# A change to a kernel

A Trainium2 kernel in raw Bass. Each change is traced through the code before it is run; then its result is given, and at the end why.

## The inputs

From the reference program:

~~~python
kernel_name = 'mk_flamingo_gated_d4_seqx_r8_8ae23c'
~~~

The reference program's inputs, by name, type and shape:

~~~text
x: float32 [128, 64, 128]
ctx_1024: float32 [128, 64, 128]
mask_BxS_ik0: int32 [128, 64]
mask_Bx1xSxS2_ik1: int32 [128, 1, 64, 64]
mask_BxS2_ik1: int32 [128, 64]
g_xattn: float32 [4]
g_ffn: float32 [4]
L0_xattn_igate_w: float32 [8, 384]
L0_xattn_igate_b: float32 [8]
L0_xattn_fgate_w: float32 [8, 384]
L0_xattn_fgate_b: float32 [8]
L0_xattn_norm_w: float32 [128]
L0_ffn_w1_w: float32 [512, 128]
L0_ffn_w1_s: float32 [512]
L0_ffn_w2_w: float32 [512, 128]
L0_ffn_w2_s: float32 [512]
L0_ffn_h1_w: float32 [512, 512]
L0_ffn_h1_s: float32 [512]
L0_ffn_h2_w: float32 [512, 512]
L0_ffn_h2_s: float32 [512]
L0_ffn_w3_w: float32 [128, 512]
L0_ffn_w3_s: float32 [128]
L1_xattn_wq: float32 [128, 128]
L1_xattn_bq: float32 [128]
L1_xattn_wk: float32 [128, 128]
L1_xattn_bk: float32 [128]
L1_xattn_wv: float32 [128, 128]
L1_xattn_bv: float32 [128]
L1_xattn_wo: float32 [128, 128]
L1_xattn_bo: float32 [128]
L1_ffn_w_gate: float32 [384, 128]
L1_ffn_w_up: float32 [384, 128]
L1_ffn_w_down: float32 [128, 384]
L2_xattn_W_out: float32 [128, 128]
L2_xattn_b_out: float32 [128]
L2_ffn_Wg: float32 [8, 128, 128]
L2_ffn_Wu: float32 [8, 128, 128]
L2_ffn_Wd: float32 [8, 128, 128]
L2_ffn_Wr: float32 [128, 8]
L2_ffn_temperature: float32 [1]
L3_xattn_Wq_w: float32 [128, 128]
L3_xattn_Wq_b: float32 [128]
L3_xattn_Wk_w: float32 [128, 128]
L3_xattn_Wk_b: float32 [128]
L3_ffn_wqkv: float32 [2, 128, 1536]
L3_ffn_q_scale: float32 [2, 64]
L3_ffn_k_scale: float32 [2, 64]
L3_ffn_wo: float32 [2, 512, 128]
L3_ffn_ln_g: float32 [2, 128]
L3_ffn_ln_b: float32 [2, 128]
L3_ffn_w1: float32 [2, 128, 682]
L3_ffn_b1: float32 [2, 682]
L3_ffn_w2: float32 [2, 341, 128]
L3_ffn_b2: float32 [2, 128]
~~~

## The kernel

This version passes the check below. Parts that the changes do not touch are left out, as marked.

~~~python
from contextlib import ExitStack
import numpy as np
import concourse.bass as bass
from concourse import mybir
F32 = mybir.dt.float32
BF16 = mybir.dt.bfloat16
I32 = mybir.dt.int32
I16 = mybir.dt.int16
ALU = mybir.AluOpType
ACT = mybir.ActivationFunctionType
AX = mybir.AxisListType.X
P = 128
S = 64
NB = 128
NT = NB * S // P
PAIRS = NT // 2
CH = 512
# ... lines 18 to 21 left out
def past(n):
    return n + 1
class Stage:
# ... lines 25 to 33 left out
    def sb(self, name, shape, dt=F32):
        return self.stack.enter_context(self.nc.sbuf_tensor(f"{self.name}_{name}", list(shape), dt))
# ... lines 36 to 46 left out
def at(it, j, lag, work):
    pair, j = it + (j + lag) // 2, (j + lag) % 2
    if not isinstance(pair, int) or 0 <= pair < PAIRS:
        work(pair, j)
def steps(eng, step, ahead=1, behind=1):
    for it in range(-ahead, ahead):
        for j in range(2):
            step(it, j)
    with eng.Fori(ahead, PAIRS - ahead) as it:
        for j in range(2):
            step(it, j)
    for it in range(PAIRS - ahead, PAIRS + behind):
        for j in range(2):
            step(it, j)
# ... lines 61 to 90 left out
        step, rooted = st.sem("step"), st.sem("rooted")
# ... lines 92 to 110 left out
def normed(dve, m, dst, t, src=None):
    src = m.X if src is None else src
    return dve.tensor_scalar(dst, src[:, t, :], m.mean[:, bass.ds(t, 1)], m.rstd[:, bass.ds(t, 1)],
                             ALU.subtract, ALU.mult)
# ... lines 115 to 120 left out
def gated_memory(nc, m, d):
    H, W = 8, 16
    KW = H * S
    with Stage(nc, "gates") as st:
        wq, wk, wv = st.sb("wq", [P, 2 * H]), st.sb("wk", [P, 2 * H]), st.sb("wv", [P, 2 * H])
        bias, weights = st.sb("bias", [P, 2 * H]), st.sem("weights")
        xn, xnT, ctxT = st.two("xn", [P, P]), st.two("xnT", [P, P]), st.two("ctxT", [P, P])
        ctx_in, normed_x, turned, copied = (st.sem2(n) for n in ("ctx_in", "normed_x", "turned", "copied"))
# ... lines 129 to 174 left out
        step, logged, cum = st.sem("step"), st.sem("logged"), st.sem("cum")
# ... lines 176 to 197 left out
    with Stage(nc, "memory") as st:
        xn, qT, ctxT = st.two("xn", [P, P]), st.two("qT", [P, P]), st.two("ctxT", [P, P])
# ... lines 200 to 204 left out
        top, low, den = st.two("top", [P, H]), st.two("low", [P, H]), st.two("den", [P, H])
# ... lines 206 to 209 left out
        ctx_in, ctx2_in, normed_x, turned, copied = (e[n] for n in ("ctx_in", "ctx2_in", "normed_x", "turned", "copied"))
# ... lines 211 to 255 left out
                        dve.tensor_reduce(top[j][:], z, AX, ALU.max).then_inc(e["max_done"][j], 1)
# ... lines 257 to 338 left out
    with Stage(nc, "headnorm") as st:
        G = 8
# ... lines 341 to 344 left out
        step, root, added = st.counter("step"), st.counter("root"), st.counter("added")
# ... lines 346 to 387 left out
def feature_major(nc, m, name, dst, router=None):
    with Stage(nc, name) as st:
        xn, xnT = st.two("xn", [P, P]), st.two("xnT", [P, P])
        normed_x, turned, copied, placed = (st.sem2(n) for n in ("normed_x", "turned", "copied", "placed"))
# ... lines 392 to 436 left out
        last = dve.bn_stats(m.S6[:, first + k, :], m.X[:, first + k, :])
    return last
def l0_ffn(nc, m, d, own):
    F = 4
    xnT = own.enter_context(nc.sbuf_tensor("l0f_xnT", [P, NT, P], F32))
    feature_major(nc, m, "l0f_turn", xnT)
    with Stage(nc, "l0f") as st:
# ... lines 444 to 451 left out
        down, scaled_y, added = st.sem2("down"), st.sem2("scaled_y"), st.sem2("added")
# ... lines 453 to 524 left out
def l2_ffn(nc, m, d, own):
    E = 8
    LOWER, UPPER, CENTER = 0.5 - float(np.log(4.0 / 3.0)), 0.5, 1.0 / float(np.e)
    xnT = own.enter_context(nc.sbuf_tensor("l2f_xnT", [P, NT, P], F32))
    wr = own.enter_context(nc.sbuf_tensor("l2f_wr", [P, E], F32))
    mix = own.enter_context(nc.sbuf_tensor("l2f_mix", [P, NT, E], F32))
# ... lines 531 to 541 left out
    with Stage(nc, "route") as st:
        inh, w, fb, mask, dist = (st.sb(n, [P, NT, E]) for n in ("inh", "w", "fb", "mask", "dist"))
        above, equal = st.sb("above", [P, NT, E, E]), st.sb("equal", [P, NT, E, E])
        total, none, some = st.sb("total", [P, NT]), st.sb("none", [P, NT]), st.sb("some", [P, NT])
        flat = lambda x: x[:].rearrange("p t e -> p (t e)")
        step, exped = st.sem("step"), st.sem("exped")
        with nc.Block() as block:
            @block.vector
            def _(dve):
# ... lines 551 to 564 left out
                dve.wait_ge(exped, 3)
# ... lines 566 to 590 left out
            def _(act):
                act.wait_ge(step, 2)
                act.activation(inh[:], mix[:], ACT.Exp, scale=-1.0).then_inc(exped, 1)
                act.wait_ge(step, 8)
                act.activation(w[:], dist[:], ACT.Exp, scale=-10.0).then_inc(exped, 1)
                act.activation(fb[:], dist[:], ACT.Exp, scale=-1.0 / 0.3).then_inc(exped, 1)
    with Stage(nc, "l2f") as st:
# ... lines 598 to 600 left out
        up, silued, hidden, down, added = (st.sem2(n) for n in ("up", "silued", "hidden", "down", "added"))
        stats = st.sem("stats")
        bank = lambda j, e, n: (m.A, m.B)[e % 2][j][:, n * CH:n * CH + CH]
        with nc.Block() as block:
# ... lines 605 to 609 left out
            def _(pe):
                pe.wait_ge(loaded, 48)
                with pe.Fori(0, NCH // 2) as it:
                    for e in range(E + 1):
                        for j in range(2):
                            if e < E:
                                x = xnT[:, bass.ds(it * 8 + 4 * j, TPC), :]
                                if e == 0:
                                    pe.wait_ge(added[j], past(it * E * TPC))
                                if e >= 2:
                                    pe.wait_ge(added[j], past(it * E * TPC + (e - 1) * TPC))
# ... lines 621 to 639 left out
            def _(dve):
                with dve.Fori(0, NCH // 2) as it:
                    for e in range(E + 1):
# ... lines 643 to 647 left out
                        for j in range(2):
                            if e >= 1:
                                f = e - 1
                                dve.wait_ge(down[j], past(it * E + f + 1))
                                if f:
                                    dve.wait_ge(added[j], past(it * E * TPC + f * TPC))
                                for t in range(TPC):
                                    tile = it * 8 + 4 * j + t
                                    dve.scalar_tensor_tensor(
                                        m.X[:, tile, :], bank(j, f, 0)[:, t * P:t * P + P],
                                        mix[:, tile, f:f + 1], m.X[:, tile, :],
                                        ALU.mult, ALU.add).then_inc(added[j], 1)
                    for j in range(2):
                        dve.wait_ge(added[j], past(it * E * TPC + E * TPC))
# ... lines 662 to 664 left out
def attention16(nc, m, d, name, projected, gate_at):
    H, W = 16, 8
    E = H // 2
    G = E // 2
    n_pair = 2 * (W + 1)
    with Stage(nc, name) as st:
        wo, bo = st.sb("wo", [P, P]), st.sb("bo", [1, P])
        loads = [(wo[:], d[f"{name}_wo"]), (bo[:], d[f"{name}_bo"])]
        if projected:
            wq, wk, wv = st.sb("wq", [P, P]), st.sb("wk", [P, P]), st.sb("wv", [P, P])
            bq, bk, bv = st.sb("bq", [P, 1]), st.sb("bk", [P, 1]), st.sb("bv", [P, P])
# ... lines 676 to 680 left out
            xnT, kT = st.two("xnT", [P, P]), st.two("kT", [P, P])
# ... lines 682 to 686 left out
        xn, ctxT = st.two("xn", [P, P]), st.two("ctxT", [P, P])
# ... lines 688 to 690 left out
        prob, pT = st.two("prob", [P, H, S]), st.two("pT", [P, 2 * G, P])
        top, inv = st.two("top", [P, H]), st.two("inv", [P, H])
        o, oT = st.two("o", [P, P]), st.two("oT", [P, P])
        loaded, masked, ones_set = st.sem("loaded"), st.sem("masked"), st.sem("ones_set")
        (ctx_in, ctx2_in, normed_x, turned, copied, proj, k_set, q_set, spread, values, scored, max_done, shifted,
         exped, p_turned, p_copied, mixed, inverted, o_done, o_turned, o_copied, out_done, added) = (
            st.sem2(n) for n in ("ctx_in", "ctx2_in", "normed_x", "turned", "copied", "proj", "k_set", "q_set",
# ... lines 698 to 700 left out
        A, G0, F = [x[:] for x in m.A], [x[:, 0:CH] for x in m.B], [x[:, CH:2 * CH] for x in m.B]
        k_in = kT if projected else ctxT
        n_masked = 5 if projected else 3
        with nc.Block() as block:
            @block.sync
            def _(sp):
                for tile, src in loads:
                    sp.dma_start(tile, src).then_inc(loaded, 16)
                with sp.Fori(0, PAIRS) as it:
                    for j in range(2):
                        sp.wait_ge((proj if projected else spread)[j], past(it))
                        sp.dma_start(ctxT[j][:], d["ctxT"][it * 2 + j]).then_inc(ctx_in[j], 16)
# ... lines 713 to 718 left out
            def _(pool):
# ... lines 720 to 722 left out
                with pool.Fori(0, PAIRS) as it:
                    for j in range(2):
                        if projected:
                            pool.wait_ge(k_set[j], past(it + 1))
                        else:
                            pool.wait_ge(ctx_in[j], past(it * 16 + 16))
                        pool.wait_ge(scored[j], past(it))
# ... lines 730 to 733 left out
                        if not projected:
                            pool.wait_ge(ctx2_in[j], past(it * 32 + 32))
                            pool.wait_ge(mixed[j], past(it))
# ... lines 737 to 742 left out
            def _(dve):
                def norm_x(it, j):
                    dve.wait_ge(turned[j], past(it))
                    normed(dve, m, xn[j][:], it * 2 + j).then_inc(normed_x[j], 1)
                def keep_v(it, j):
                    dve.wait_ge(q_set[j], past(it + 1))
                    dve.wait_ge(mixed[j], past(it))
# ... lines 750 to 756 left out
                def shift(it, j):
                    s = per_head(A[j], H, S)
                    dve.wait_ge(scored[j], past(it + 1))
                    dve.tensor_reduce(top[j][:], s, AX, ALU.max).then_inc(max_done[j], 1)
                    dve.wait_ge(max_done[j], past(it + 1))
                    dve.wait_ge(p_turned[j], past(it))
                    dve.tensor_tensor(prob[j][:], s, spread_heads(top[j][:], S), ALU.subtract)\
                       .then_inc(shifted[j], 1)
                def outputs(it, j):
                    out = G0[j][:, 0:H * (W + 1)].rearrange("p (h w) -> p h w", h=H)
                    dve.wait_ge(mixed[j], past(it + 1))
                    dve.reciprocal(inv[j][:], out[:, :, W]).then_inc(inverted[j], 1)
                    dve.wait_ge(inverted[j], past(it + 1))
# ... lines 770 to 772 left out
                def update(it, j):
                    t = it * 2 + j
                    dve.wait_ge(out_done[j], past(it + 1))
                    dve.scalar_tensor_tensor(m.X[:, t, :], G0[j][:, P:2 * P],
                                             m.tanh_g[:, gate_at:gate_at + 1], m.X[:, t, :],
                                             ALU.mult, ALU.add).then_inc(added[j], 1)
                    dve.wait_ge(added[j], past(it + 1))
                    dve.bn_stats(m.S6[:, t, :], m.X[:, t, :])
# ... lines 781 to 792 left out
                def step(it, j):
                    at(it, j, 0, shift)
                    at(it, j, -2, update)
                    at(it, j, -1, outputs)
                    at(it, j, 2, norm_x)
                    if projected:
                        at(it, j, 1, keep_v)
                steps(dve, step)
            @block.scalar
            def _(act):
# ... lines 803 to 807 left out
                def copy_x(it, j):
                    act.wait_ge(turned[j], past(it + 1))
                    if projected:
                        act.wait_ge(proj[j], past(it))
                        act.copy(xnT[j][:], F[j][:, 0:P]).then_inc(copied[j], 1)
                    else:
                        act.wait_ge(scored[j], past(it))
                        keep_q(j, lambda dst, src, u: act.copy(dst, src)).then_inc(q_set[j], 1)
                def set_k(it, j):
                    act.wait_ge(turned[j], past(it + 1))
                    act.wait_ge(spread[j], past(it))
                    act.activation(kT[j][:], F[j][:, P:2 * P], ACT.Identity, bias=bk[:]).then_inc(k_set[j], 1)
                def set_q(it, j):
                    act.wait_ge(proj[j], past(it + 1))
                    act.wait_ge(scored[j], past(it))
                    keep_q(j, lambda dst, src, u: act.activation(dst, src, ACT.Identity, bias=bq[u * S:u * S + S]))\
                        .then_inc(q_set[j], 1)
                def exps(it, j):
                    act.wait_ge(shifted[j], past(it + 1))
                    if projected:
                        for b in range(2):
                            p = prob[j][:, b * E:b * E + E]
                            last = act.activation(p, p, ACT.Exp, scale=scale[:, bass.ds(it * 4 + 2 * j + b, 1)])
                    else:
                        last = act.activation(prob[j][:], prob[j][:], ACT.Exp, scale=float(P) ** -0.5)
                    last.then_inc(exped[j], 1)
                def copy_p(it, j):
                    act.wait_ge(p_turned[j], past(it + 1))
                    act.wait_ge(mixed[j], past(it))
                    act.copy(pT[j][:], A[j].rearrange("p (g q) -> p g q", g=2 * G)).then_inc(p_copied[j], 1)
                def copy_o(it, j):
                    act.wait_ge(o_turned[j], past(it + 1))
                    act.wait_ge(out_done[j], past(it))
                    act.copy(oT[j][:], G0[j][:, 0:P]).then_inc(o_copied[j], 1)
                act.wait_ge(loaded, 16 * len(loads))
                act.wait_ge(masked, n_masked)
                def step(it, j):
                    at(it, j, -2, copy_o)
                    at(it, j, -1, copy_p)
                    at(it, j, 1, copy_x)
                    if projected:
                        at(it, j, 1, set_k)
                    at(it, j, 0, exps)
                    if projected:
                        at(it, j, 1, set_q)
                steps(act, step)
            @block.tensor
            def _(pe):
                def turn_x(it, j):
                    pe.wait_ge(normed_x[j], past(it + 1))
                    if projected:
                        pe.wait_ge(values[j], past(it))
                        pe.wait_ge(ctx_in[j], past(it * 16 + 16))
                        pe.matmul(F[j][:, P:2 * P], wk[:], ctxT[j][:], start=True, stop=True)
                        for b in range(2):
                            for u in range(2):
                                pe.matmul(F[j][u * S:u * S + S, (2 + b) * P:(3 + b) * P],
                                          ctxT[j][:, b * S:b * S + S], wv[:], start=True, stop=True)
                    else:
                        pe.wait_ge(q_set[j], past(it))
                    pe.transpose(F[j][:, 0:P], xn[j][:], m.ident[:]).then_inc(turned[j], 1)
                def project_q(it, j):
                    pe.wait_ge(copied[j], past(it + 1))
                    pe.wait_ge(k_set[j], past(it + 1))
                    pe.matmul(F[j][:, 0:P], wq[:], xnT[j][:], start=True, stop=True).then_inc(proj[j], 1)
                def scores(it, j):
                    pe.wait_ge(p_copied[j], past(it))
                    pe.wait_ge(spread[j], past(it + 1))
                    pe.wait_ge(q_set[j], past(it + 1))
                    for b in range(2):
                        s = A[j][:, b * CH:b * CH + CH]
                        if not projected:
                            pe.matmul(s, m.ident_bf[:], repeat_heads(masks[:, it * 4 + 2 * j + b, :], E),
                                      start=True, stop=False)
                        last = pe.matmul(s, qx[j][:, b].rearrange("p u q -> p (u q)"), kx[j][:, b],
                                         start=projected, stop=True)
                    last.then_inc(scored[j], 1)
                def turn_p(it, j):
                    pe.wait_ge(exped[j], past(it + 1))
                    p = prob[j][:].rearrange("p h k -> p (h k)")
                    for g in range(2 * G):
                        last = pe.transpose(A[j][:, g * P:g * P + P], p[:, g * P:g * P + P], m.ident[:])
                    last.then_inc(p_turned[j], 1)
                def mix(it, j):
                    pe.wait_ge(p_copied[j], past(it + 1))
                    pe.wait_ge(values[j], past(it + 1))
                    pe.wait_ge(added[j], past(it))
                    for b in range(2):
                        for u in range(2):
                            for g in range(G):
                                pair = u * G + g
                                last = pe.matmul(G0[j][b * S:b * S + S, pair * n_pair:(pair + 1) * n_pair],
                                                 pT[j][:, b * G + g, u * S:u * S + S],
                                                 vd[j][:, b, pair].rearrange("p u w -> p (u w)"),
                                                 start=True, stop=True)
                    last.then_inc(mixed[j], 1)
                def turn_o(it, j):
                    pe.wait_ge(o_done[j], past(it + 1))
                    pe.transpose(G0[j][:, 0:P], o[j][:], m.ident[:]).then_inc(o_turned[j], 1)
                def project_o(it, j):
                    pe.wait_ge(o_copied[j], past(it + 1))
                    y = G0[j][:, P:2 * P]
                    pe.matmul(y, m.ones_row[:], bo[:], start=True, stop=False)
                    pe.matmul(y, oT[j][:], wo[:], start=False, stop=True).then_inc(out_done[j], 1)
                pe.wait_ge(loaded, 16 * len(loads))
                pe.wait_ge(masked, n_masked)
                pe.wait_ge(ones_set, 4)
                def step(it, j):
                    at(it, j, 0, scores)
                    at(it, j, -2, turn_o)
                    at(it, j, -1, turn_p)
                    at(it, j, 1, turn_x)
                    at(it, j, -2, project_o)
                    at(it, j, -1, mix)
                    if projected:
                        at(it, j, 1, project_q)
                steps(pe, step)
def l1_xattn(nc, m, d, own):
    attention16(nc, m, d, "l1x", True, 1)
def l2_xattn(nc, m, d, own):
    attention16(nc, m, d, "l2x", False, 2)
def l3_xattn(nc, m, d, own):
    with Stage(nc, "l3x") as st:
        wq, wk, bq, bk = st.sb("wq", [P, P]), st.sb("wk", [P, P]), st.sb("bq", [P, 1]), st.sb("bk", [P, 1])
        raw = st.sb("raw", [P, NT, S], I32)
        factor, extra = st.sb("factor", [P, NT, S]), st.sb("extra", [P, NT, S])
        loads = [(wq, "l3x_wq"), (wk, "l3x_wk"), (bq, "l3x_bq"), (bk, "l3x_bk"), (raw, "l3x_mask")]
        xn, xnT, ctxT, qT, kT = (st.two(n, [P, P]) for n in ("xn", "xnT", "ctxT", "qT", "kT"))
        val = st.two("val", [P, 2, P])
        probs, pT = st.two("prob", [P, P]), st.two("pT", [P, P])
# ... lines 938 to 948 stand in the diff
                for tile, src in loads:
                    sp.dma_start(tile[:], d[src]).then_inc(loaded, 16)
                with sp.Fori(0, PAIRS) as it:
                    for j in range(2):
                        sp.wait_ge(proj[j], past(it))
                        sp.dma_start(ctxT[j][:], d["ctxT"][it * 2 + j]).then_inc(ctx_in[j], 16)
                        sp.wait_ge(mixed[j], past(it))
# ... lines 956 to 961 stand in the diff
                dve.wait_ge(loaded, 16 * len(loads))
# ... lines 963 to 1046 stand in the diff
        own_max, all_max, step = st.sem("own_max"), st.sem("all_max"), st.sem("step")
        with nc.Block() as block:
            @block.vector
            def _(dve):
                dve.tensor_reduce(own[:], maxima, AX, ALU.max).then_inc(own_max, 1)
                dve.wait_ge(all_max, 1)
                dve.tensor_scalar(scale, all_[:], 1.0 / 32767.0, 1e-12, ALU.mult, ALU.max).then_inc(step, 1)
                dve.wait_ge(step, 1)
                dve.reciprocal(inverse, scale)
            @block.gpsimd
            def _(pool):
                pool.wait_ge(own_max, 1)
                pool.partition_all_reduce(all_[:], own[:], P, bass.bass_isa.ReduceOp.max).then_inc(all_max, 1)
def l1_ffn(nc, m, d, own):
    F = 3
    BLOCK = 32
    NBL = 3 * F * P // BLOCK
    sb = lambda n, s, dt=F32: own.enter_context(nc.sbuf_tensor("l1f_" + n, s, dt))
    wT = sb("wT", [P, 3 * F, P])
    xT = sb("xT", [P, NT, P])
    upq, gateq = sb("upq", [P, F, NT * P], I16), sb("gateq", [P, F, NT * P], I16)
    maxima = sb("maxima", [P, 2, NCH * F])
    sc = sb("sc", [P, 16])
    rnd = sb("rnd", [P, 1])
    col = lambda n: sc[:, n:n + 1]
    X_S, X_R, U_S, U_R, G_S, G_R, H_S, H_R, O_S, O_R, TMP, GH_R, O_F, GATE, O_U = range(15)
    banks = [[r[j][:, h * CH:h * CH + CH] for r in (m.A, m.B) for h in range(2)] for j in range(2)]
    with Stage(nc, "l1f_w") as st:
        w, q = st.sb("w", [P, 3 * F * P]), st.sb("q", [P, 3 * F * P])
        big, inv = st.sb("big", [P, NBL]), st.sb("inv", [P, NBL])
        loaded, step, turned, ready = st.sem("loaded"), st.sem("step"), st.sem("turned"), st.sem("ready")
        with nc.Block() as block:
            @block.sync
            def _(sp):
                sp.dma_start(w[:], d["l1f_w"]).then_inc(loaded, 16)
            @block.vector
            def _(dve):
                blocks = lambda x: x[:].rearrange("p (n k) -> p n k", k=BLOCK)
                count = [0]
                def then(ins):
# ... lines 1087 to 1091 left out
                then(dve.tensor_reduce(big[:], blocks(w), AX, ALU.max, apply_absolute_value=True))
                then(dve.tensor_scalar(big[:], big[:], 1.0 / 7.0, 1e-12, ALU.mult, ALU.max))
                then(dve.reciprocal(inv[:], big[:]))
                then(dve.tensor_tensor(blocks(q), blocks(w), spread_heads(inv[:], BLOCK), ALU.mult))
# ... lines 1096 to 1103 left out
            def _(pe):
                pe.wait_ge(ready, 1)
                for n in range(3 * F):
                    last = pe.transpose(banks[n % 2][n // 2 % 4][:, n // 8 * P:n // 8 * P + P],
                                        q[:, n * P:n * P + P], m.ident[:])
                last.then_inc(turned, 1)
    with Stage(nc, "l1f_xmax") as st:
        xn = st.two("xn", [P, P])
        normed_x, found = st.sem2("normed_x"), st.sem2("found")
        xmax = st.sb("xmax", [P, NT])
        with nc.Block() as block:
            @block.vector
            def _(dve):
                with dve.Fori(0, PAIRS) as it:
                    for j in range(2):
                        dve.wait_ge(found[j], past(it))
                        normed(dve, m, xn[j][:], it * 2 + j).then_inc(normed_x[j], 1)
                    for j in range(2):
                        dve.wait_ge(normed_x[j], past(it + 1))
                        dve.tensor_reduce(xmax[:, bass.ds(it * 2 + j, 1)], xn[j][:], AX, ALU.max,
                                          apply_absolute_value=True).then_inc(found[j], 1)
        quantizer(nc, m, "l1f_xs", xmax[:], col(X_S), col(X_R))
    with Stage(nc, "l1f_x") as st:
        xn, xr = st.two("xn", [P, P]), st.two("xr", [P, P])
        normed_x, rounded, quantized, turned, copied = (
            st.sem2(n) for n in ("normed_x", "rounded", "quantized", "turned", "copied"))
        with nc.Block() as block:
            @block.vector
            def _(dve):
                with dve.Fori(0, PAIRS) as it:
                    for j in range(2):
                        dve.wait_ge(rounded[j], past(it))
                        normed(dve, m, xn[j][:], it * 2 + j).then_inc(normed_x[j], 1)
                    for j in range(2):
                        dve.wait_ge(normed_x[j], past(it + 1))
                        dve.wait_ge(turned[j], past(it))
                        dve.tensor_scalar(xr[j][:], xn[j][:], col(X_R), ROUND, ALU.mult, ALU.add).then_inc(rounded[j], 1)
# ... lines 1141 to 1145 left out
            def _(pe):
                with pe.Fori(0, PAIRS) as it:
                    for j in range(2):
                        pe.wait_ge(quantized[j], past(it + 1))
                        pe.wait_ge(copied[j], past(it))
                        pe.transpose(m.A[j][:, 0:P], xr[j][:], m.ident[:]).then_inc(turned[j], 1)
            @block.scalar
            def _(act):
                with act.Fori(0, PAIRS) as it:
                    for j in range(2):
                        act.wait_ge(turned[j], past(it + 1))
                        act.copy(xT[:, it * 2 + j, :], m.A[j][:, 0:P]).then_inc(copied[j], 1)
    with Stage(nc, "l1f_ugmax") as st:
        made, seen = st.sem2("made"), st.sem2("seen")
        with nc.Block() as block:
# ... lines 1161 to 1169 left out
            def _(dve):
                with dve.Fori(0, NCH) as it:
                    for o in range(F):
                        for n in range(2):
                            dve.wait_ge(made[n], past(it * F + o + 1))
                            dve.tensor_reduce(maxima[:, n, bass.ds(it * F + o, 1)], banks[n][o], AX, ALU.max,
# ... lines 1176 to 1178 left out
    def tokens(t, o, it):
        return t[:, o, bass.ds(it * CH, CH)]
    with Stage(nc, "l1f_ug") as st:
        ur, gr, sig, h = (st.sb(n, [P, F, CH]) for n in ("ur", "gr", "sig", "h"))
        made, up_rounded, gate_rounded, up_kept, gate_kept, siged, clipped, rounded, times, seen = (
            st.counter(n) for n in ("made", "up_rounded", "gate_rounded", "up_kept", "gate_kept", "siged", "clipped",
                                "rounded", "times", "seen"))
        with nc.Block() as block:
# ... lines 1187 to 1195 left out
            def _(act):
                with act.Fori(0, NCH) as it:
                    for o in range(F):
# ... lines 1199 to 1201 left out
                        act.activation(ur[:, o], banks[0][o], ACT.Identity, scale=col(U_R), bias=rnd[:])\
                           .then_inc(up_rounded, 1)
                        act.wait_ge(gate_kept, past(it * F))
                        act.activation(gr[:, o], banks[1][o], ACT.Identity, scale=col(G_R), bias=rnd[:])\
                           .then_inc(gate_rounded, 1)
                    for o in range(F):
                        act.wait_ge(gate_kept, past(it * F + o + 1))
                        act.wait_ge(times, past(it * F))
                        act.activation(sig[:, o], tokens(gateq, o, it), ACT.Sigmoid, scale=col(G_S)).then_inc(siged, 1)
            @block.vector
            def _(dve):
                with dve.Fori(0, NCH) as it:
# ... lines 1214 to 1227 left out
                    for o in range(F):
                        n = it * F + o + 1
                        dve.wait_ge(rounded, past(n))
                        dve.scalar_tensor_tensor(h[:, o], sig[:, o], -ROUND, tokens(gateq, o, it), ALU.add, ALU.mult)\
                           .then_inc(times, 1)
                    for o in range(F):
                        dve.wait_ge(times, past(it * F + o + 1))
# ... lines 1235 to 1238 left out
            step = st.sem("step")
# ... lines 1240 to 1252 left out
    with Stage(nc, "l1f_h") as st:
        sig, h, hr = (st.sb(n, [P, F, CH]) for n in ("sig", "h", "hr"))
        siged, clipped, rounded, times, h_rounded, kept, product, seen = (
            st.counter(n) for n in ("siged", "clipped", "rounded", "times", "h_rounded", "kept", "product", "seen"))
        with nc.Block() as block:
            @block.scalar
            def _(act):
                with act.Fori(0, NCH) as it:
                    for o in range(F):
                        act.wait_ge(times, past(it * F))
                        act.activation(sig[:, o], tokens(gateq, o, it), ACT.Sigmoid, scale=col(G_S)).then_inc(siged, 1)
                    for o in range(F):
                        act.wait_ge(times, past(it * F + o + 1))
# ... lines 1266 to 1269 left out
            def _(dve):
                with dve.Fori(0, NCH) as it:
# ... lines 1272 to 1277 left out
                    for o in range(F):
                        dve.wait_ge(rounded, past(it * F + o + 1))
                        dve.wait_ge(seen, past(it * F))
                        dve.scalar_tensor_tensor(h[:, o], sig[:, o], -ROUND, tokens(gateq, o, it), ALU.add, ALU.mult)\
                           .then_inc(times, 1)
# ... lines 1283 to 1296 left out
    with Stage(nc, "l1f_down") as st:
        prod, oq, y = st.two("prod", [P, F, CH]), st.two("oq", [P, F, CH]), st.two("y", [P, CH])
        multiplied, rounded, quantized, down, scaled, added, used = (
            st.sem2(n) for n in ("multiplied", "rounded", "quantized", "down", "scaled", "added", "used"))
        with nc.Block() as block:
            @block.vector
            def _(dve):
                with dve.Fori(0, NCH // 2) as it:
# ... lines 1305 to 1315 left out
                    for j in range(2):
                        dve.wait_ge(down[j], past(it + 1))
                        dve.tensor_scalar(y[j][:], banks[j][0], m.tanh_g[:, 5:6], None, ALU.mult).then_inc(scaled[j], 1)
# ... lines 1319 to 1342 left out
INNER = HEADS3 * W3
HID3 = int(P * 4 * 2 / 3)
PARTS3 = [(n, min(P, HID3 - n)) for n in range(0, HID3, P)]
def local_attention(nc, m, d, y, layer):
    G = HEADS3 // 2
    with Stage(nc, f"la{layer}") as st:
        wq, wk, wv = (st.sb(n, [P, INNER]) for n in ("wq", "wk", "wv"))
# ... lines 1350 to 1357 left out
        sq, qk, turned = (st.two(n, [P, 2, INNER]) for n in ("sq", "qk", "turned"))
        length, rlen = st.two("length", [P, 2 * HEADS3]), st.two("rlen", [P, 2 * HEADS3])
        qT = st.two("qT", [P, G, P])
        kd = st.two("kd", [P, G, 2, 2, S])
        vd = st.two("vd", [P, 2, G, 2, W3 + 1])
        prob, pT = st.two("prob", [P, HEADS3, S]), st.two("pT", [P, G, P])
        top, inv = st.two("top", [P, HEADS3]), st.two("inv", [P, HEADS3])
# ... lines 1365 to 1385 left out
        with nc.Block() as block:
# ... lines 1387 to 1391 left out
            def _(act):
                def copy_y(it, j):
                    act.wait_ge(y_turned[j], past(it))
                    act.copy(ys[j][:], y[:, it * 2 + j, :]).then_inc(y_copied[j], 1)
# ... lines 1396 to 1408 left out
                def values(it, j):
                    act.wait_ge(v_made[j], past(it + 1))
                    act.wait_ge(mixed[j], past(it))
                    keep_v(act.copy, j, 1).then_inc(v_kept_high[j], 1)
                def copy_qk(it, j):
                    act.wait_ge(qk_turned[j], past(it + 1))
                    act.wait_ge(scored[j], past(it))
                    act.copy(qT[j][:], blocks(F0[j])).then_inc(q_copied[j], 1)
                    keep_k(act.copy, j, 1).then_inc(k_kept_high[j], 1)
                def exps(it, j):
                    act.wait_ge(shifted[j], past(it + 1))
                    act.activation(prob[j][:], prob[j][:], ACT.Exp, scale=8.0).then_inc(exped[j], 1)
                def copy_p(it, j):
                    act.wait_ge(p_turned[j], past(it + 1))
                    act.wait_ge(mixed[j], past(it))
                    act.copy(pT[j][:], blocks(G1[j])).then_inc(p_copied[j], 1)
# ... lines 1425 to 1429 left out
                def step(it, j):
                    at(it, j, 2, copy_y)
                    at(it, j, 0, copy_qk)
                    at(it, j, -1, copy_p)
                    at(it, j, 2, copy_h)
                    at(it, j, 0, exps)
                    at(it, j, 2, squares)
                    at(it, j, 1, values)
                    at(it, j, -1, copy_o)
# ... lines 1439 to 1508 left out
                def step(it, j):
                    at(it, j, 1, normalize)
                    at(it, j, 0, keys)
                    at(it, j, 0, shift)
                    at(it, j, 1, cosines)
                    at(it, j, -1, outputs)
                    at(it, j, 1, rotate_k)
                    at(it, j, 1, values)
                    at(it, j, 2, lengths)
                    at(it, j, -2, add)
# ... lines 1519 to 1542 left out
            def _(pe):
# ... lines 1544 to 1570 left out
                def scores(it, j):
                    pe.wait_ge(o_copied[j], past(it))
                    pe.matmul(G0[j], m.ident_bf[:], repeat_heads(m.causal_bf[:], HEADS3), start=True, stop=False)
                    pe.wait_ge(q_copied[j], past(it + 1))
                    pe.wait_ge(k_kept_low[j], past(it + 1))
                    pe.wait_ge(k_kept_high[j], past(it + 1))
                    for b in range(2):
                        for g in range(G):
                            last = pe.matmul(G0[j][b * S:b * S + S, g * P:g * P + P], qT[j][:, g, b * S:b * S + S],
                                             kd[j][:, g, b].rearrange("p u k -> p (u k)"), start=False,
                                             stop=(g == G - 1))
                    last.then_inc(scored[j], 1)
                def turn_p(it, j):
                    pe.wait_ge(exped[j], past(it + 1))
                    pe.wait_ge(added[j], past(it))
                    p = prob[j][:].rearrange("p h k -> p (h k)")
                    for g in range(G):
                        last = pe.transpose(G1[j][:, g * P:g * P + P], p[:, g * P:g * P + P], m.ident[:])
                    last.then_inc(p_turned[j], 1)
                def mix(it, j):
                    pe.wait_ge(p_copied[j], past(it + 1))
                    n = 2 * (W3 + 1)
                    for b in range(2):
                        for g in range(G):
                            dst = (G0, G1)[g // 2][j]
                            last = pe.matmul(dst[b * S:b * S + S, g % 2 * n:g % 2 * n + n],
                                             pT[j][:, g, b * S:b * S + S],
                                             vd[j][:, b, g].rearrange("p u w -> p (u w)"), start=True, stop=True)
                    last.then_inc(mixed[j], 1)
# ... lines 1600 to 1604 left out
                def project(it, j):
                    pe.wait_ge(o_copied[j], past(it + 1))
                    for g in range(G):
                        last = pe.matmul(G1[j][:, 0:P], oT[j][:, g], wo[:, g], start=(g == 0), stop=(g == G - 1))
                    last.then_inc(out_done[j], 1)
                pe.wait_ge(loaded, 16 * len(loads))
                pe.wait_ge(ones_set, 8)
                def step(it, j):
                    at(it, j, 0, turn_qk)
                    at(it, j, -1, turn_p)
                    at(it, j, -2, project)
                    at(it, j, 0, scores)
                    at(it, j, 2, turn_y)
                    at(it, j, -1, mix)
                    at(it, j, 2, make_qk)
                    at(it, j, 1, make_v)
                    at(it, j, -1, turn_o)
# ... lines 1622 to 1635 left out
        (moved, h_set, stat, parts, terms, aggregated, rooted, normed_h, turned, copied, up, gelued, hidden, down, added) = (
            st.sem2(n) for n in ("moved", "h_set", "stat", "parts", "terms", "aggregated", "rooted", "normed_h", "turned",
                                 "copied", "up", "gelued", "hidden", "down", "added"))
# ... lines 1639 to 1765 left out
class Memory:
    def __init__(self, nc, ctx):
        def sb(name, shape, dt=F32):
            return ctx.enter_context(nc.sbuf_tensor(name, list(shape), dt))
        self.X = sb("X", [P, NT, P])
        self.S6 = sb("S6", [P, NT, 6])
        self.mean, self.rstd = sb("mean", [P, NT]), sb("rstd", [P, NT])
        self.ident, self.ident_bf = sb("ident", [P, P]), sb("ident_bf", [P, P], BF16)
# ... lines 1774 to 1781 left out
        self.gates, self.tanh_g = sb("gates", [P, 8]), sb("tanh_g", [P, 8])
        self.ones_row = sb("ones_row", [1, P])
        self.A = [ctx.enter_context(nc.psum_tensor(f"A{j}", [P, 1024], F32)) for j in range(2)]
        self.B = [ctx.enter_context(nc.psum_tensor(f"B{j}", [P, 1024], F32)) for j in range(2)]
# ... lines 1786 to 1912 left out
~~~

## The check

Each version is built for the chip and then run in the instruction-level simulator with its race detector on. The run must end, and the outputs must be finite and agree with the reference within bounds. A version can fail by a data race, a semaphore race, a deadlock, NaN or inf, wrong values, a read of memory that it has not written, or a refusal by the build. The simulator fills memory that was never written with NaN and refuses most reads of bytes that still belong to an earlier tile.

## Change 1, to the kernel above

~~~diff
--- before.py
+++ after.py
@@ -938,11 +938,11 @@
         prob = [x[:, 0:S] for x in probs]
         top, total, inv = (st.two(n, [P, 1]) for n in ("top", "total", "inv"))
         loaded, masked, zeroed = st.sem("loaded"), st.sem("masked"), st.sem("zeroed")
-        (ctx_in, val_in, normed_x, turned, copied, proj, q_set, scored, times, plus, max_done, shifted, exped,
-         p_turned, p_copied, mixed, inverted, added) = (
+        (ctx_in, val_in, normed_x, turned, copied, proj, q_set, scored, times, plus, max_done, exped,
+         p_turned, p_copied, mixed, inverted, gated, added) = (
             st.sem2(n) for n in ("ctx_in", "val_in", "normed_x", "turned", "copied", "proj", "q_set", "scored",
-                                 "times", "plus", "max_done", "shifted", "exped", "p_turned", "p_copied", "mixed",
-                                 "inverted", "added"))
+                                 "times", "plus", "max_done", "exped", "p_turned", "p_copied", "mixed",
+                                 "inverted", "gated", "added"))
         with nc.Block() as block:
             @block.sync
             def _(sp):
@@ -956,6 +956,32 @@
                         sp.dma_start(val[j][0:S], d["ctx"][:, bass.ds(it * 4 + 2 * j, 2), :]).then_inc(val_in[j], 16)
             @block.vector
             def _(dve):
+                def norm_x(it, j):
+                    dve.wait_ge(turned[j], past(it))
+                    normed(dve, m, xn[j][:], it * 2 + j).then_inc(normed_x[j], 1)
+                def weigh(it, j):
+                    t = it * 2 + j
+                    dve.wait_ge(scored[j], past(it + 1))
+                    dve.wait_ge(p_turned[j], past(it))
+                    dve.tensor_tensor(prob[j], m.B[j][:, 0:S], factor[:, t, :], ALU.mult).then_inc(times[j], 1)
+                    dve.wait_ge(times[j], past(it + 1))
+                    dve.tensor_tensor(prob[j], prob[j], extra[:, t, :], ALU.add).then_inc(plus[j], 1)
+                    dve.wait_ge(plus[j], past(it + 1))
+                    dve.tensor_reduce(top[j][:], prob[j], AX, ALU.max, negate=True).then_inc(max_done[j], 1)
+                def invert(it, j):
+                    dve.wait_ge(exped[j], past(it + 1))
+                    dve.reciprocal(inv[j][:], total[j][:]).then_inc(inverted[j], 1)
+                    dve.wait_ge(inverted[j], past(it + 1))
+                    dve.tensor_scalar(inv[j][:], inv[j][:], m.tanh_g[:, 3:4], None, ALU.mult).then_inc(gated[j], 1)
+                def update(it, j):
+                    t = it * 2 + j
+                    dve.wait_ge(gated[j], past(it + 1))
+                    dve.wait_ge(mixed[j], past(it + 1))
+                    dve.scalar_tensor_tensor(m.X[:, t, :], m.B[j][:, 2 * P:3 * P], inv[j][:], m.X[:, t, :],
+                                             ALU.mult, ALU.add).then_inc(added[j], 1)
+                def measure(it, j):
+                    dve.wait_ge(added[j], past(it + 1))
+                    dve.bn_stats(m.S6[:, it * 2 + j, :], m.X[:, it * 2 + j, :])
                 for j in range(2):
                     dve.memset(val[j][S:P], 0.0).then_inc(zeroed, 1)
                     dve.memset(probs[j][:, S:P], 0.0).then_inc(zeroed, 1)
@@ -963,84 +989,77 @@
                 dve.tensor_scalar(factor[:], raw[:], float(P) ** -0.5, None, ALU.mult)
                 dve.tensor_scalar(extra[:], raw[:], 0, -1e9, ALU.is_equal, ALU.mult).then_inc(masked, 1)
                 dve.wait_ge(masked, 1)
-                with dve.Fori(0, PAIRS) as it:
-                    for j in range(2):
-                        dve.wait_ge(turned[j], past(it))
-                        normed(dve, m, xn[j][:], it * 2 + j).then_inc(normed_x[j], 1)
-                    for j in range(2):
-                        t = it * 2 + j
-                        dve.wait_ge(scored[j], past(it + 1))
-                        dve.wait_ge(p_turned[j], past(it))
-                        dve.tensor_tensor(prob[j], m.B[j][:, 0:S], factor[:, t, :], ALU.mult).then_inc(times[j], 1)
-                        dve.wait_ge(times[j], past(it + 1))
-                        dve.tensor_tensor(prob[j], prob[j], extra[:, t, :], ALU.add).then_inc(plus[j], 1)
-                        dve.wait_ge(plus[j], past(it + 1))
-                        dve.tensor_reduce(top[j][:], prob[j], AX, ALU.max, negate=True).then_inc(max_done[j], 1)
-                    for j in range(2):
-                        t = it * 2 + j
-                        dve.wait_ge(exped[j], past(it + 1))
-                        dve.reciprocal(inv[j][:], total[j][:]).then_inc(inverted[j], 1)
-                        dve.wait_ge(inverted[j], past(it + 1))
-                        dve.wait_ge(mixed[j], past(it + 1))
-                        dve.tensor_scalar(xn[j][:], m.B[j][:, 2 * P:3 * P], inv[j][:], m.tanh_g[:, 3:4],
-                                          ALU.mult, ALU.mult).then_inc(shifted[j], 1)
-                        dve.wait_ge(shifted[j], past(it + 1))
-                        dve.tensor_tensor(m.X[:, t, :], m.X[:, t, :], xn[j][:], ALU.add).then_inc(added[j], 1)
-                        dve.wait_ge(added[j], past(it + 1))
-                        dve.bn_stats(m.S6[:, t, :], m.X[:, t, :])
+                def step(it, j):
+                    at(it, j, 2, norm_x)
+                    at(it, j, -2, update)
+                    at(it, j, 0, weigh)
+                    at(it, j, -2, measure)
+                    at(it, j, -1, invert)
+                steps(dve, step)
             @block.scalar
             def _(act):
+                def copy_x(it, j):
+                    act.wait_ge(turned[j], past(it + 1))
+                    act.wait_ge(proj[j], past(it))
+                    act.copy(xnT[j][:], m.A[j][:, 0:P]).then_inc(copied[j], 1)
+                def set_qk(it, j):
+                    act.wait_ge(proj[j], past(it + 1))
+                    act.wait_ge(scored[j], past(it))
+                    act.activation(kT[j][:], m.A[j][:, P:2 * P], ACT.Identity, bias=bk[:])
+                    act.activation(qT[j][:], m.A[j][:, 2 * P:3 * P], ACT.Identity, bias=bq[:]).then_inc(q_set[j], 1)
+                def exps(it, j):
+                    act.wait_ge(max_done[j], past(it + 1))
+                    act.wait_ge(inverted[j], past(it))
+                    act.activation(prob[j], prob[j], ACT.Exp, bias=top[j][:], accum_out=total[j][:])\
+                       .then_inc(exped[j], 1)
+                def copy_p(it, j):
+                    act.wait_ge(p_turned[j], past(it + 1))
+                    act.wait_ge(mixed[j], past(it))
+                    act.copy(pT[j][:], m.B[j][:, CH:CH + P]).then_inc(p_copied[j], 1)
                 act.wait_ge(loaded, 16 * len(loads))
-                with act.Fori(0, PAIRS) as it:
-                    for j in range(2):
-                        act.wait_ge(turned[j], past(it + 1))
-                        act.wait_ge(proj[j], past(it))
-                        act.copy(xnT[j][:], m.A[j][:, 0:P]).then_inc(copied[j], 1)
-                    for j in range(2):
-                        act.wait_ge(proj[j], past(it + 1))
-                        act.wait_ge(scored[j], past(it))
-                        act.activation(kT[j][:], m.A[j][:, P:2 * P], ACT.Identity, bias=bk[:])
-                        act.activation(qT[j][:], m.A[j][:, 2 * P:3 * P], ACT.Identity, bias=bq[:]).then_inc(q_set[j], 1)
-                    for j in range(2):
-                        act.wait_ge(max_done[j], past(it + 1))
-                        act.wait_ge(inverted[j], past(it))
-                        act.activation(prob[j], prob[j], ACT.Exp, bias=top[j][:], accum_out=total[j][:])\
-                           .then_inc(exped[j], 1)
-                    for j in range(2):
-                        act.wait_ge(p_turned[j], past(it + 1))
-                        act.wait_ge(mixed[j], past(it))
-                        act.copy(pT[j][:], m.B[j][:, CH:CH + P]).then_inc(p_copied[j], 1)
+                def step(it, j):
+                    at(it, j, -1, copy_p)
+                    at(it, j, 2, copy_x)
+                    at(it, j, 1, set_qk)
+                    at(it, j, 0, exps)
+                steps(act, step)
             @block.tensor
             def _(pe):
+                def turn_x(it, j):
+                    pe.wait_ge(normed_x[j], past(it + 1))
+                    pe.wait_ge(q_set[j], past(it))
+                    pe.transpose(m.A[j][:, 0:P], xn[j][:], m.ident[:]).then_inc(turned[j], 1)
+                def project(it, j):
+                    pe.wait_ge(ctx_in[j], past(it * 16 + 16))
+                    pe.wait_ge(copied[j], past(it + 1))
+                    pe.matmul(m.A[j][:, P:2 * P], wk[:], ctxT[j][:], start=True, stop=True)
+                    pe.matmul(m.A[j][:, 2 * P:3 * P], wq[:], xnT[j][:], start=True, stop=True).then_inc(proj[j], 1)
+                def scores(it, j):
+                    pe.wait_ge(q_set[j], past(it + 1))
+                    pe.wait_ge(added[j], past(it))
+                    for b in range(2):
+                        last = pe.matmul(m.B[j][b * S:b * S + S, 0:S], qT[j][:, b * S:b * S + S],
+                                         kT[j][:, b * S:b * S + S], start=True, stop=True)
+                    last.then_inc(scored[j], 1)
+                def turn_p(it, j):
+                    pe.wait_ge(exped[j], past(it + 1))
+                    pe.transpose(m.B[j][:, CH:CH + P], probs[j][:], m.ident[:]).then_inc(p_turned[j], 1)
+                def mix(it, j):
+                    pe.wait_ge(p_copied[j], past(it + 1))
+                    pe.wait_ge(val_in[j], past(it * 16 + 16))
+                    for b in range(2):
+                        last = pe.matmul(m.B[j][b * S:b * S + S, 2 * P:3 * P], pT[j][:, b * S:b * S + S],
+                                         val[j][:, b], start=True, stop=True)
+                    last.then_inc(mixed[j], 1)
                 pe.wait_ge(loaded, 16 * len(loads))
                 pe.wait_ge(zeroed, 4)
-                with pe.Fori(0, PAIRS) as it:
-                    for j in range(2):
-                        pe.wait_ge(normed_x[j], past(it + 1))
-                        pe.wait_ge(q_set[j], past(it))
-                        pe.transpose(m.A[j][:, 0:P], xn[j][:], m.ident[:]).then_inc(turned[j], 1)
-                    for j in range(2):
-                        pe.wait_ge(ctx_in[j], past(it * 16 + 16))
-                        pe.wait_ge(copied[j], past(it + 1))
-                        pe.matmul(m.A[j][:, P:2 * P], wk[:], ctxT[j][:], start=True, stop=True)
-                        pe.matmul(m.A[j][:, 2 * P:3 * P], wq[:], xnT[j][:], start=True, stop=True).then_inc(proj[j], 1)
-                    for j in range(2):
-                        pe.wait_ge(q_set[j], past(it + 1))
-                        pe.wait_ge(shifted[j], past(it))
-                        for b in range(2):
-                            last = pe.matmul(m.B[j][b * S:b * S + S, 0:S], qT[j][:, b * S:b * S + S],
-                                             kT[j][:, b * S:b * S + S], start=True, stop=True)
-                        last.then_inc(scored[j], 1)
-                    for j in range(2):
-                        pe.wait_ge(exped[j], past(it + 1))
-                        pe.transpose(m.B[j][:, CH:CH + P], probs[j][:], m.ident[:]).then_inc(p_turned[j], 1)
-                    for j in range(2):
-                        pe.wait_ge(p_copied[j], past(it + 1))
-                        pe.wait_ge(val_in[j], past(it * 16 + 16))
-                        for b in range(2):
-                            last = pe.matmul(m.B[j][b * S:b * S + S, 2 * P:3 * P], pT[j][:, b * S:b * S + S],
-                                             val[j][:, b], start=True, stop=True)
-                        last.then_inc(mixed[j], 1)
+                def step(it, j):
+                    at(it, j, 0, scores)
+                    at(it, j, -1, turn_p)
+                    at(it, j, 2, turn_x)
+                    at(it, j, 1, project)
+                    at(it, j, -1, mix)
+                steps(pe, step)
 def quantizer(nc, m, name, maxima, scale, inverse):
     with Stage(nc, name) as st:
         own, all_ = st.sb("own", [P, 1]), st.sb("all", [P, 1])
~~~

### Trace

1. Hunk by hunk.
- Semaphore list: `shifted` goes, `gated` comes.
- DVE definitions: `norm_x`, `weigh`, `invert`, `update`, `measure` over `xn`, `prob`, `top`, `total`, `inv`, `m.X`, `m.S6`, and both regions of bank 0 of `m.B[j]`.
- DVE loop: the two-per-trip loop becomes `steps` with lags 2, -2, 0, -2, -1. The product no longer passes through `xn`.
- ACT: `copy_p` -1, `copy_x` 2, `set_qk` 1, `exps` 0.
- PE: `scores` 0, `turn_p` -1, `turn_x` 2, `project` 1, `mix` -1. `scores` waits on `added` in place of `shifted`.
- SP keeps its loop and waits.

2. Names. Both the target tuple and the string list hold 18 entries in the same order: ..., `max_done`, `exped`, `p_turned`, `p_copied`, `mixed`, `inverted`, `gated`, `added`. The old list also had 18, so the semaphore count is unchanged. No `shifted` remains in the new stage.

3. Coverage. NT = 128*64/128 = 64 and PAIRS = 32. With k = 2*it + j as the tile and s as the step, `at` gives k = s + lag. `steps` runs it = -1, 0, then Fori 1..30, then 31, 32, so s = -2..65.
- Lag 2: s = -2 gives tile 0. In the Fori, it = 30 gives pair 31. At it = 31 and 32 the pair is 32 and 33, and is skipped. Tiles 0..63 once.
- Lag -2: it = -1, 0 are skipped; Fori it = 1 gives pair 0; it = 32 gives pair 31. All 64 tiles.
- Lag 1: it = -1, j = 1 gives pair 0, j 0; Fori it = 30, j = 1 gives pair 31, j 0; it = 31, j = 0 gives pair 31, j 1. Complete.
- Lag -1: it = 0, j = 1 gives tile 0; it = 32, j = 0 gives tile 63. Complete.
Inside the Fori, `at` cannot skip, but its pairs stay in 0..31 for every lag. No index is out of range.

4. Semaphore values. `past(n)` is n + 1, so `wait_ge(x, past(0))` asks for 1 before any increment; the start value is set in left-out lines of `Stage` and the diff does not touch it. Tile (it, j) waits for its own event with `past(it + 1)` and for the earlier same-parity tile k-2 with `past(it)`. Each semaphore is raised once per tile by one engine in tile order. `gated[j]` is raised once in `invert` and waited once in `update`. The count is right.

5. Could step s close a cycle?
- DVE: `norm_x`(s+2) needs `turned`(s), from PE step s-2. `update`(s-2) needs `gated`(s-2) from DVE step s-1 and `mixed`(s-2) from PE step s-1. `weigh`(s) needs `scored`(s) from PE step s and `p_turned`(s-2) from step s-1. `invert`(s-1) needs `exped`(s-1) from ACT step s-1.
- PE: `scores`(s) needs `q_set`(s) from ACT step s-1 and `added`(s-2) from DVE step s, which stands before `weigh`. `turn_p`(s-1) needs `exped`(s-1), earlier step. `turn_x`(s+2) needs `normed_x`(s+2), first in DVE step s, and `q_set`(s). `project`(s+1) needs `copied`(s+1) from ACT step s-1. `mix`(s-1) needs `p_copied`(s-1) from ACT step s.
- ACT: `copy_p`(s-1) needs `p_turned`(s-1) from PE's second call. `copy_x`(s+2) needs `turned`(s+2) from its third. `set_qk`(s+1) needs `proj`(s+1) from its fourth. `exps`(s) needs `max_done`(s) from DVE `weigh`, and `inverted`(s-2) from DVE step s-1.
A legal order exists: norm_x, update, scores, turn_p, copy_p, turn_x, copy_x, project, set_qk, weigh, exps, mix, measure, invert. Every edge points forward.

6. Does SP starve `project`? Before loading `ctxT` for tile s+1, SP must issue `val` for tile s, which waits `mixed`(s-2), produced in PE step s-1. Then it waits `proj`(s-1), from step s-2. Both precede `project`(s+1) in PE step s. At the start, `project`(0) at s = -1 needs only `ctxT` of tile 0, behind waits of value 1; for `project`(2) at s = 1, SP needs `mixed`(-1), again the initial value, and `proj`(0). No deadlock.

7. Bank 0 of `m.B[j]` holds scores at 0:64 and the mix at 256:384. The Trainium skill's PSUM page says two engines on one bank and quadrant collide even at disjoint columns. For one parity: `scores`(k) waits `added`(k-2), so the DVE read by `update`(k-2) is over. `weigh` waits `scored`. `mix`(k) follows `p_copied`, which follows `p_turned`, `exped`, `max_done`; the last comes after DVE's PSUM read in `times`. `update` waits `mixed`. Example, parity 0: scores(2) at s = 2 waits `added[0]` for tile 0; mix(2) comes at s = 3, update(2) at s = 4. Serial throughout.

8. Bank 1 of `m.B[j]`: PE `turn_p`(k) writes 512:640 and ACT `copy_p`(k) reads. `turn_p`(k) waits only `exped`. Could `copy_p`(k-2) still be reading? PE executed `mix`(k-2) first, with `pe.wait_ge(p_copied[j], past(it + 1))`. Closed.

9. `m.A[j]` bank 0: `turn_x`(k) waits `q_set`(k-2), after ACT's two reads. `copy_x` waits `turned`, `project` waits `copied`, `set_qk` waits `proj`. One engine at a time. Every matmul here is a single start/stop product, so no open group can lose its accumulate bits.

10. Two-slot SBUF buffers, since stages now overlap.
- `xn`: rewritten for k+2 after `turned`(k); the old temporary use is gone.
- `xnT`: rewritten after `proj`(k). `kT`, `qT`: after `scored`(k-2). `ctxT`: after `proj`(k-2).
- `prob`: `weigh`(k) after `p_turned`(k-2). `top`: its reader `exps`(k-2) precedes `p_turned`(k-2), so the same wait covers it.
- `total`: `exps`(k) waits `inverted`(k-2), whose reciprocal is the only reader.
- `pT`, `val`: both wait `mixed`(k-2).

11. `inv` is the delicate one: it is written twice and lives until `update`. `invert`(k) runs at step k+1 and overwrites the slot read by `update`(k-2) at step k; `measure`(k-2), also step k, waits `added`(k-2), so that read has completed. Within `invert`, `dve.wait_ge(inverted[j], past(it + 1))` orders reciprocal and scaling. `dve.wait_ge(gated[j], past(it + 1))` protects the pointer scalar; the VectorE page warns that such a scalar, read by the next DVE op with no semaphore between the two, is stale.

12. `m.X`: `norm_x`(k) reads tile k at step k-2, `update`(k) writes it at k+2, `measure`(k) waits `added`(k). At s = 20 the tiles touched are 22 and 18, disjoint. `norm_x` uses `m.mean` and `m.rstd`, while `measure` writes only `m.S6`.

13. Operands and arithmetic. The new `scalar_tensor_tensor` has one PSUM tensor, one SBUF tensor and a fp32 [P, 1] scalar, so it respects the limit of one PSUM input; all start at partition 0. Result: mix * (g/total) + X, against the old (mix/total)*g + X, differing only in rounding. The in-place [P, 1] `tensor_scalar` with `m.tanh_g[:, 3:4]` and `None` has the form of the `l1f_down` scaling.

14. First reads. The zero halves of `val` and `probs` precede `pe.wait_ge(zeroed, 4)`. `factor` and `extra` precede `dve.wait_ge(masked, 1)`; `factor` itself carries no increment but sits ahead of `extra` on a queue the skill calls strict FIFO. `top` and `total` are written before their readers through `max_done` and `exped`.

15. Weighing. No fault was found in coverage, counts, cycles, banks, slots or arithmetic. The riskiest new access is the `inv` slot held from `invert` to `update` across steps, closed by the `gated` wait and by the `added` wait in `measure`. The remaining risk lies in left-out lines such as `Stage` and in register use by the lagged loop expressions. The forecast is a pass.

Verdict before the run: it passes the check (chance of passing: 93 in 100).

### Result

The version passed the check.

## Why change 1 passed

A near version deadlocked:

~~~text
DeadlockException: Deadlock detected!
simulate(): machine quiescent with 15 timeline(s) still parked — deadlock:
  Core 0: PE waits for DVE, DVE waits for PE.
  The program has branches, so an instruction said to be still to come may never run.
  Core 0: PE is stuck at I-6620 (Matmult, kernel.py:1041): l3x_added0 (Sem137) is 1 and must be >= 2. DVE I-6360 (TensorScalarPtr, kernel.py:980) would add 1, but comes 10 instructions after I-6328, where DVE is stuck; 2 more instructions would add to it.
[cut]
~~~

From that version to this one:

~~~diff
--- before.py
+++ after.py
@@ -992,8 +992,8 @@
                 def step(it, j):
                     at(it, j, 2, norm_x)
+                    at(it, j, -2, update)
                     at(it, j, 0, weigh)
+                    at(it, j, -2, measure)
                     at(it, j, -1, invert)
-                    at(it, j, -2, update)
-                    at(it, j, -2, measure)
                 steps(dve, step)
             @block.scalar
~~~

PE runs `at(it, j, 0, scores)` first in each step, and `scores` waits `pe.wait_ge(added[j], past(it))`, which is the `update` of two tiles earlier. DVE performs that `update` in the same step s, while `weigh` of tile s waits for `scored` of tile s. The passing order is `at(it, j, -2, update)` and then `at(it, j, 0, weigh)`, so DVE raises `added` for tile s-2 before it waits for `scored` of tile s. `update` itself needs only `gated` and `mixed` of tile s-2, both produced in step s-1.

The near version puts `weigh` and `invert` before `update`. At s = 2, PE's `scores` of tile 2 asks for `past(1)` = 2. The message shows "l3x_added0 (Sem137) is 1 and must be >= 2", so no `added[0]` increment had landed. It places the DVE TensorScalarPtr that would add 1 ten instructions after DVE's stuck I-6328. That instruction is likely `weigh`'s wait on `scored[0]`; the message does not name it. PE waits for DVE and DVE for PE.

The rule comes from the code and the message: each queue blocks at its first unmet wait, so an increment behind that wait cannot satisfy the other engine.

On a chip. No chip run of this version is shown, and a pass in the simulator leaves that open.

The trace in hindsight. Step 5 decided it: "`scores`(s) needs `q_set`(s) from ACT step s-1 and `added`(s-2) from DVE step s, which stands before `weigh`". This is the edge that the near version reverses. Step 15 ranks the `inv` slot as the riskiest access; the near run shows that the DVE order was a way to break it, and step 5 had already closed that. Step 4 left the start value open. The message, read with `past(0)` = 1, supports a start of 1 for `added0`. The pass settles in the simulator the doubts about `Stage` and the registers. Step 14's remark on `factor` rests on queue order together with the wait on `masked`, in lines that the change does not touch.

To carry over. When a loop is turned into lagged stages, list for each engine the order of stages within one step, and check that an increment another engine needs in that step stands before any wait on that engine's answer.
